# A change to a kernel

A Trainium2 kernel in raw Bass. Each change is traced through the code before it is run; then its result is given, and at the end why.

## The inputs

From the reference program:

~~~python
kernel_name = 'mk_cond_seq_d2_seqx_r2_1871d7'
~~~

The reference program's inputs, by name, type and shape:

~~~text
x: float32 [8, 512, 576]
cond_1152: float32 [8, 576]
L0_cond_W_qkv: float32 [576, 1728]
L0_cond_b_qkv: float32 [1728]
L0_cond_W_proj: float32 [576, 576]
L0_cond_b_proj: float32 [576]
L0_cond_W_fc1: float32 [576, 2304]
L0_cond_b_fc1: float32 [2304]
L0_cond_W_fc2: float32 [2304, 576]
L0_cond_b_fc2: float32 [576]
L0_cond_W_ada: float32 [576, 3456]
L0_cond_b_ada: float32 [3456]
L1_cond_P: float32 [576, 64]
L1_cond_W: float32 [2016, 576]
L1_cond_b: float32 [2016]
~~~

## The kernel

This version passes the check below. Parts that the changes do not touch are left out, as marked.

~~~python
import concourse.bass as bass
import numpy as np
from concourse import mybir
from contextlib import ExitStack
BATCH, TOKENS, C = 8, 512, 576
HEADS = 16
HD = C // HEADS
FF = 4 * C
RANK = 64
PAR = 128
KT = 4
REM = C - KT * PAR
HALF = C // 2
TT = TOKENS // PAR
# ... lines 15 to 18 left out
for _n in range(1, 13):
# ... lines 20 to 27 left out
RING = 4
# ... lines 29 to 39 left out
MOVES = {(s, p): 0 for s in range(RING) for p in range(2)}
MOVES_AFTER = []
for _t in range(QK_TILES):
    for _h, _k, _r, _n, _p in pieces(_t):
        MOVES[_h % RING, _t % 2] += 3
# ... lines 45 to 47 left out
SLOTS = TT * HEADS
EARLY_QK = 3
FIRST_SLOT = [(0, ("v", 1, 0)), (2, ("v", 1, 1)), (4, ("qk", 3)), (6, ("v", 1, 2)), (7, ("tr", 0)), (9, ("p", 0, 0)),
              (11, ("p", 0, 1)), (11, ("tr", 1)), (12, ("qk", 4)), (14, ("p", 1, 0)), (15, ("qk", 5)), (17, ("p", 1, 1)),
              (19, ("tr", 2)), (20, ("v", 1, 3)), (21, ("p", 2, 0)), (22, ("p", 2, 1)), (23, ("tr", 3)), (24, ("qk", 6)),
# ... lines 53 to 58 stand in the diff
MAX_LEAD = 10
STAT_SLOT, INVERT_SLOT, NORM_SLOT = 36, 39, 40
LOAD_SLOT, RESIDUAL_SLOT = 32, 48
EARLY = 5
EARLY_SLOT = 28
ACT_LAG, DVE_LAG = 1, 1
ELIM_SLOT = {TT * _h: _h for _h in range(HEADS)}
# ... lines 66 to 71 stand in the diff
    return not isinstance(b, int) or 0 <= b * SLOTS + n < BATCH * SLOTS
PARTS_AT = {n: [] for n in range(SLOTS)}
ENDS_AT = {n: [] for n in range(-2, SLOTS)}
POS, _uses = {}, 0
for _n, _u in FIRST_SLOT:
    _two = _u[0] in ("v", "qk", "p")
    _last = _n + (_two and _u not in IN_ONE_SLOT)
    for _part in range(2 if _two else 1):
        PARTS_AT[min(_n + _part, _last)].append((_u, _part))
# ... lines 81 to 85 left out
for _it in range(-1, BATCH + 1):
    for _n, _u in FIRST_SLOT:
        if 0 <= _it + shift(_u) < BATCH:
            G_TABLE[_it, _u] = _g
# ... lines 90 to 96 stand in the diff
def g_use(it, unit):
    return G_TABLE[it, unit] if isinstance(it, int) else it * G_ALL + (G_SHIFT + POS[unit])
def g_bank(it, unit):
    return (G_TABLE[it, unit] if isinstance(it, int) else POS[unit]) % 2
def build(nc, x, cond_t, w_ada, b_ada, w_qk, b_qk, w_v, b_v, w_proj, b_proj, w_fc1, b_fc1, w_fc2,
# ... lines 102 to 108 stand in the diff
    def sb(ctx, name, shape, dt=fp32):
        return ctx.enter_context(nc.sbuf_tensor(name, shape, dt))
    def f32(ap):
        return ap.bitcast(fp32)
    def alone(engine):
        engine.nop(nofuse=True)
    with every:
        PB = [every.enter_context(nc.psum_tensor(f"bank{i}", [PAR, 512], fp32)) for i in range(8)]
        ident = sb(every, "ident", [PAR, PAR])
        adaT = sb(every, "adaT", [PAR, 4, KT + 1, BATCH])
        siluT = sb(every, "siluT", [PAR, KT + 1, BATCH])
        chol = sb(every, "chol", [RANK, 3 * RANK])
        lu = sb(every, "lu", [RANK, RANK])
        dcol = sb(every, "dcol", [RANK, 1])
        scol = sb(every, "scol", [RANK, 1])
        invroot = sb(every, "invroot", [RANK, 1])
        below = sb(every, "below", [RANK, RANK])
# ... lines 126 to 166 left out
        def load_x(engine, b):
            engine.dma_start(xln[:, :, :].unsqueeze(1), xb[bass.ds(b, 1)].rearrange("o p t c -> p o t c")).then_inc(x_in, 16)
# ... lines 169 to 176 left out
        def invert(pool, b):
            pool.wait_ge(mv_done, TT * (b + 1))
            alone(pool)
            pool.tensor_scalar(rstd[:, 0, :], mv[:, :, 1], LN_EPS, None, ALU.add).then_inc(rstd_step, 1)
            pool.wait_ge(rstd_step, 2 * b + 1)
            pool.tensor_tensor(rstd[:, 1, :], rstd[:, 0, :], mhalf[:, :], ALU.pow).then_inc(rstd_step, 1)
        def normalise(dve, b, tt):
            dve.wait_ge(rstd_step, 2 * b + 2)
            dve.tensor_scalar(xln[:, tt, :], xln[:, tt, :], mv[:, tt, 0:1], rstd[:, 1, tt:tt + 1],
                              ALU.subtract, ALU.mult).then_inc(ln_norm, 1)
        with nc.Block() as block:
# ... lines 188 to 206 left out
            def _(pool):
                load_x(pool, 0)
                pool.memset(ident[:, :], 0.0).then_inc(const_ready, 1)
                pool.memset(below[:, :], 0.0).then_inc(const_ready, 1)
                pool.memset(dcol[:, :], 0.0).then_inc(const_ready, 1)
# ... lines 212 to 237 left out
            def _(dve):
# ... lines 239 to 243 left out
                for t in range(KT + 1):
                    dve.tensor_scalar(bvb[:, t, :], bvb[:, t, :], bv[:, t:t + 1], None, ALU.mult).then_inc(bvb_done, 1)
                dve.wait_ge(g_mm, 1)
                dve.wait_ge(const_ready, 6)
                dve.tensor_copy(chol[:, 0:RANK], PB[5][0:RANK, 0:RANK]).then_inc(chol_init, 1)
                dve.tensor_copy(chol[:, RANK:2 * RANK], ident[0:RANK, 0:RANK]).then_inc(chol_init, 1)
                dve.tensor_copy(chol[:, 2 * RANK:3 * RANK], ptop[:, :]).then_inc(chol_init, 1)
                for tt in range(TT):
                    statistics(dve, 0, tt)
                def split_lo(i):
                    src, dst, n, t = STAGES[i]
                    dve.wait_ge(hi_done, i + 1)
                    if t < KT:
                        dve.tensor_tensor(dst[:, KT + t, :], stage[i % 3][:, 0:n], f32(dst[:, t, :]), ALU.subtract).then_inc(lo_done, 1)
                    else:
                        dve.tensor_tensor(dst[REM:PAR, 2 * KT, :], stage[i % 3][0:REM, 0:n], f32(dst[0:REM, 2 * KT, :]), ALU.subtract).then_inc(lo_done, 1)
                dve.wait_ge(bada_in, 16)
                for i, (c0, n) in enumerate(ADA_CHUNKS):
                    dve.wait_ge(ada_mm, i + 1)
                    dve.tensor_tensor(ada[:, c0:c0 + n], PB[i % 2][0:BATCH, 0:n], bada[:, c0:c0 + n], ALU.add).then_inc(ada_rows, 1)
# ... lines 264 to 269 left out
                for j in range(4):
                    for rows, f0, f1 in ((PAR, 0, KT), (REM, KT, KT + 1)):
                        dve.tensor_scalar(adaT[0:rows, j, f0:f1, :],
                                          PB[4][0:rows, 40 * j + 8 * f0:40 * j + 8 * f1].rearrange("p (f b) -> p f b", b=BATCH),
                                          float(j % 2), None, ALU.add).then_inc(adaT_done, 1)
# ... lines 275 to 277 left out
                for half in range(2):
                    dve.tensor_tensor(beff[:, half * HALF:(half + 1) * HALF], PB[2 + half][:, 0:HALF],
                                      bproj[:, half * HALF:(half + 1) * HALF], ALU.add).then_inc(beff_done, 1)
# ... lines 281 to 285 left out
                dve.tensor_tensor(bias2[32:33, :], beff[32:33, :], f32(bhi[32:33, :]), ALU.subtract).then_inc(beff_done, 1)
# ... lines 287 to 320 left out
        acts = ExitStack()
        hT = sb(acts, "hT", [PAR, A_PARTS, TOKENS], fp32r)
        vv = sb(acts, "vv", [PAR, TT, HEADS, 2 * HD + 1], fp32r)
        qkhi = [sb(acts, f"qkhi{i}", [PAR, TOKENS], fp32r) for i in range(2)]
        qklo = [sb(acts, f"qklo{i}", [PAR, TOKENS], fp32r) for i in range(2)]
        qs = [sb(acts, f"qs{i}", [MROW + 1, TOKENS], fp32r) for i in range(RING)]
        ks = [sb(acts, f"ks{i}", [MROW + 1, TOKENS], fp32r) for i in range(RING)]
        negm = [sb(acts, f"negm{i}", [PAR, TT]) for i in range(2)]
        mrow = [sb(acts, f"mrow{i}", [TT, PAR], fp32r) for i in range(2)]
        pf = [sb(acts, f"pf{i}", [PAR, TOKENS]) for i in range(2)]
        phi = [sb(acts, f"phi{i}", [PAR, TOKENS], fp32r) for i in range(2)]
        plo = [sb(acts, f"plo{i}", [PAR, TOKENS], fp32r) for i in range(2)]
        ots = [sb(acts, f"ots{i}", [2 * HD + 1, TOKENS]) for i in range(2)]
        recip = [sb(acts, f"recip{i}", [PAR, TT]) for i in range(2)]
        oraw = [sb(acts, f"oraw{i}", [PAR, TT, HD]) for i in range(2)]
        early = sb(acts, "early", [PAR, TT, EARLY * HD])
        oo = sb(acts, "oo", [PAR, TT, C])
        aT = sb(acts, "aT", [PAR, A_PARTS, PAR], fp32r)
# ... lines 339 to 345 stand in the diff
            small[:, i:i + 1] for i in range(9))
# ... lines 347 to 353 stand in the diff
        qk_hi = sem("qk_hi")
        moved = {(s, p): sem(f"moved{s}{p}") for s in range(RING) for p in range(2)}
        m_full, m_read, mT, mrow_done = sem("m_full"), sem("m_read"), sem("mT"), sem("mrow_done")
        mrow_in = [sem("mrow_in0"), sem("mrow_in1")]
        s_full, exp_f, exp_hi, p_lo, pv = sem("s_full"), sem("exp_f"), sem("exp_hi"), sem("p_lo"), sem("pv")
        ot_done, oT, recip_done, o_read, o_norm = sem("ot_done"), sem("oT"), sem("recip_done"), sem("o_read"), sem("o_norm")
        early_moved = sem("early_moved")
        ax_full, ax_free = sem("ax_full"), sem("ax_free")
# ... lines 362 to 368 stand in the diff
                for n in range(SLOTS):
                    slot(b, n)
            with engine.Fori(1, BATCH - 1) as b:
# ... lines 372 to 380 left out
        def v_use(b, half, tt):
            return g_use(b - shift(("v", half, tt)), ("v", half, tt))
        with nc.Block() as block:
            @block.sync
            def _(sp):
                for key in MOVES:
                    sp.sem_inc(moved[key], 16)
                sp.wait_ge(fixed, CONSTANTS)
                def slot(b, n):
                    for _, t in [u for u in units(b, ENDS_AT[n]) if u[0] == "qk"]:
                        bt = b + shift(("qk", t))
                        sp.wait_ge(g_free, g_use(b, ("qk", t)) + 3)
                        seen = set()
                        for h, is_k, r, rows, p0 in pieces(t):
                            if h not in seen:
                                if is_there(bt, TT * (h - RING)):
                                    sp.wait_ge(s_full, bt * SLOTS + TT * (h - RING + 1))
                                seen.add(h)
                            hi, lo = qkhi[t % 2][p0:p0 + rows, :], qklo[t % 2][p0:p0 + rows, :]
                            dst = (ks if is_k else qs)[h % RING]
                            for j, part in enumerate((hi, hi, lo) if is_k else (hi, lo, hi)):
                                sp.dma_start(f32(dst[j * HD + r:j * HD + r + rows, :]), f32(part)).then_inc(moved[h % RING, t % 2], 16)
                run(sp, slot)
            @block.gpsimd
            def _(pool):
                pool.memset(minus1[:, :], -1.0).then_inc(fixed, 1)
                pool.sem_inc(xo_done, 2)
# ... lines 408 to 439 stand in the diff
                    pool.wait_ge(elim, base + 1)
                    pool.tensor_tensor(invroot[:, :], dcol[:, :], mhalf[0:RANK, 0:1], ALU.pow).then_inc(elim, 1)
# ... lines 442 to 484 stand in the diff
                        pool.wait_ge(x1_out, 16 * TT * (b - 1))
                    load_x(pool, b)
                def load_residual(b):
                    if not isinstance(b, int) or b < BATCH - 1:
                        pool.wait_ge(g_full, g_use(b, ("ln", KT)) + 1)
                    if isinstance(b, int) and b == BATCH - 1:
                        pool.wait_ge(x1_out, 16 * TT * b)
                    pool.dma_start(xln[:, :, :].unsqueeze(1), xb[bass.ds(b, 1)].rearrange("o p t c -> p o t c")).then_inc(r_in, 16)
                    if not isinstance(b, int) or b >= 1:
                        pool.wait_ge(g_free, g_use(b, ("p", TT - 1, 1)) + 3)
                    pool.dma_start(gate[:, :], ada_d[bass.ds(b, 1), 2 * C:3 * C].partition_broadcast(PAR)).then_inc(gate_in, 16)
                def divide(b, n):
                    h = (n // TT - 1) % HEADS
                    pool.wait_ge(o_read, b * HEADS + n // TT + 1)
# ... lines 499 to 502 left out
                    else:
                        if h == EARLY and (not isinstance(b, int) or b >= 1):
                            pool.wait_ge(g_full, g_use(b, ("tr", TT - 1)) + 1)
                        head = oo[:, :, h * HD:(h + 1) * HD]
                    pool.tensor_tensor(head, oraw[h % 2][:, :, :], recip[h % 2][:, :].unsqueeze(2).to_broadcast([PAR, TT, HD]), ALU.mult).then_inc(o_norm, 1)
                def add_x(b, it, qt):
                    pool.wait_ge(r_in, 16 * (b + 1))
                    pool.wait_ge(g_free, g_use(it, ("p", qt, 1)) + 3)
                    pool.tensor_tensor(xln[:, qt, :], xln[:, qt, :], xo[qt % 2][:, :], ALU.add).then_inc(xo_done, 1)
                    pool.wait_ge(xo_done, b * TT + qt + 3)
                    pool.dma_start(x1b[bass.ds(b, 1), :, qt, :].rearrange("o p c -> p o c"), xln[:, qt, :].unsqueeze(1)).then_inc(x1_out, 16)
                def slot(b, n, phase):
                    if n % TT == 3 and is_there(b, n - TT):
# ... lines 516 to 519 left out
                    if n == LOAD_SLOT and has_next(b):
                        load_next_x(b + 1)
                    if n == INVERT_SLOT and has_next(b):
                        invert(pool, b + 1)
# ... lines 524 to 530 stand in the diff
                with pool.Fori(1, BATCH // 2) as b:
                    for n in range(SLOTS):
                        slot(b, n, 0)
                turn_to_signs()
# ... lines 535 to 542 left out
            def _(act):
                act.sem_inc(ot_done, 1)
                act.sem_inc(mrow_done, 1)
                def hT_his(it, f):
                    act.wait_ge(modulated, (it + 1) * (KT + 1) + f + 1)
                    bank = G[g_bank(it, ("ln", f))]
# ... lines 549 to 553 left out
                def v_his(it, half, tt):
                    u = ("v", half, tt)
                    act.wait_ge(g_full, g_use(it, u) + 1)
                    act.activation(vv[:, tt, 8 * half:8 * half + 8, 0:HD], G[g_bank(it, u)][:, 0:HALF].rearrange("p (h d) -> p h d", d=HD), ACT.Copy).then_inc(v_hi, 1)
                def qk_his(it, t):
                    u = ("qk", t)
                    b = it + shift(u)
                    act.wait_ge(g_full, g_use(it, u) + 1)
# ... lines 562 to 565 left out
                    act.activation(qkhi[t % 2][:, :], G[g_bank(it, u)][:, :], ACT.Identity, bias=bqk[:, t:t + 1]).then_inc(qk_hi, 1)
                def a_his(it, qt):
# ... lines 568 to 571 left out
                    act.wait_ge(g_full, g_use(it, u) + 1)
                    act.activation(aT[0:REM, 2 * KT, :], G[g][0:REM, 0:PAR], ACT.Copy).then_inc(a_hi, 1)
                    act.activation(aT[REM:PAR, 2 * KT, :], G[g][0:REM, 0:PAR], ACT.Copy).then_inc(a_hi, 1)
# ... lines 575 to 587 left out
                def copy_mrow(b, h):
                    act.wait_ge(mT, b * HEADS + h + 1)
                    if is_there(b, TT * (h - 2)):
                        act.wait_ge(mrow_in[h % 2], b * (8 * HEADS) + 16 * (h // 2))
                    act.activation(mrow[h % 2][:, :], XM, ACT.Copy).then_inc(mrow_done, 1)
                def move_mrow(b, h):
                    act.wait_ge(mrow_done, b * HEADS + h + 2)
                    act.dma_start(f32(qs[h % RING][MROW:MROW + 1, :]), f32(mrow[h % 2][:, :])).then_inc(mrow_in[h % 2], 16)
                def move_early(b):
                    act.wait_ge(o_norm, b * HEADS + EARLY + 2)
                    if not isinstance(b, int) or b >= 1:
                        act.wait_ge(g_full, g_use(b, ("tr", TT - 1)) + 1)
                    act.activation(oo[:, :, 0:EARLY * HD], early[:, :, :], ACT.Copy).then_inc(early_moved, 1)
                def slot(b, n):
# ... lines 602 to 605 left out
                    if (n + 5) % TT == 0 and is_there(b, n + 5):
                        copy_mrow(b, (n + 5) // TT)
                    if (n + 4) % TT == 0 and is_there(b, n + 4):
                        move_mrow(b, (n + 4) // TT)
                    if n == EARLY_SLOT and is_there(b, 0):
# ... lines 611 to 622 left out
            @block.vector
            def _(dve):
                for i in range(RING):
# ... lines 626 to 631 stand in the diff
                def modulate(it, f):
                    rows = PAR if f < KT else REM
                    bank = G[g_bank(it, ("ln", f))][0:rows, :]
                    dve.wait_ge(g_full, g_use(it, ("ln", f)) + 1)
                    dve.tensor_scalar(bank, bank, adaT[0:rows, 1, f, bass.ds(it + 1, 1)], adaT[0:rows, 0, f, bass.ds(it + 1, 1)],
                                      ALU.mult, ALU.add).then_inc(modulated, 1)
                def hT_los(it, f):
# ... lines 639 to 642 left out
                    dve.tensor_tensor(part, G[g_bank(it, ("ln", f))][0:rows, :], f32(hi), ALU.subtract).then_inc(g_free, 1)
                def v_los(it, half, tt):
# ... lines 645 to 647 left out
                    dve.tensor_tensor(heads[:, :, HD + 1:2 * HD + 1], G[g_bank(it, u)][:, 0:HALF].rearrange("p (h d) -> p h d", d=HD),
                                      f32(heads[:, :, 0:HD]), ALU.subtract).then_inc(g_free, 1)
                def qk_los(it, t):
                    u = ("qk", t)
                    dve.wait_ge(qk_hi, (it + shift(u)) * QK_TILES + t + 1)
                    dve.scalar_tensor_tensor(qklo[t % 2][:, :], G[g_bank(it, u)][:, :], bqk[:, t:t + 1], f32(qkhi[t % 2][:, :]),
                                             ALU.add, ALU.subtract).then_inc(g_free, 1)
                def a_los(it, qt):
                    g = g_bank(it, ("tr", qt))
                    dve.wait_ge(a_hi, 3 * ((it - 1) * TT + qt) + 1)
                    dve.tensor_tensor(aT[:, KT:2 * KT, :], XA, f32(aT[:, 0:KT, :]), ALU.subtract).then_inc(ax_free, 1)
                    dve.wait_ge(a_hi, 3 * ((it - 1) * TT + qt) + 3)
                    dve.tensor_tensor(aT[0:REM, A_PARTS - 1, :], G[g][0:REM, 0:PAR], f32(aT[0:REM, 2 * KT, :]),
                                      ALU.subtract).then_inc(g_free, 1)
                def gated(it, qt, half):
                    u = ("p", qt, half)
                    if half == 0:
                        dve.wait_ge(gate_in, 16 * it)
                        dve.wait_ge(xo_done, (it - 1) * TT + qt + 1)
# ... lines 667 to 672 stand in the diff
                        dve.wait_ge(mT, b * HEADS + m // TT - 1)
                    dve.tensor_reduce(negm[m // TT % 2][:, m % TT:m % TT + 1], M[m % 2][:, :], AX.X, ALU.max, negate=True).then_inc(m_read, 1)
                def p_los(b, n):
                    dve.wait_ge(exp_f, b * SLOTS + n + 1)
                    dve.wait_ge(exp_hi, b * SLOTS + n + 1)
                    if is_there(b, n - 2):
                        dve.wait_ge(pv, b * SLOTS + n - 1)
                    dve.tensor_tensor(plo[n % 2][:, :], pf[n % 2][:, :], f32(phi[n % 2][:, :]), ALU.subtract).then_inc(p_lo, 1)
                def read_o(b, n):
                    ho, i = b * HEADS + n // TT - 1, (n // TT - 1) % 2
# ... lines 683 to 688 left out
                    dve.tensor_reduce(oraw[i][:, :, :], pair, AX.X, ALU.add).then_inc(o_read, 1)
                def slot(b, n):
                    if is_there(b, n + MAX_LEAD - 1):
                        row_max(b, n + MAX_LEAD - 1)
                    if is_there(b, n):
                        p_los(b, n)
                    if n % TT == 2 and is_there(b, n - TT):
                        read_o(b, n)
                    for u in units(b, ENDS_AT.get(n - DVE_LAG, [])):
# ... lines 698 to 701 left out
                        if u[0] == "qk":
                            qk_los(b, u[1])
                        if u[0] == "tr":
# ... lines 705 to 710 stand in the diff
                    if STAT_SLOT <= n < STAT_SLOT + TT and has_next(b):
                        statistics(dve, b + 1, n - STAT_SLOT)
                    if NORM_SLOT <= n < NORM_SLOT + TT // 2 and has_next(b):
# ... lines 714 to 717 left out
            def _(pe):
                pe.sem_inc(oT, 2)
                pe.wait_ge(fixed, CONSTANTS)
# ... lines 721 to 724 left out
                def transpose_x(it, f):
                    rows = PAR if f < KT else REM
                    u = ("ln", f)
                    pe.wait_ge(g_free, g_use(it, u) + 1)
                    alone(pe)
# ... lines 730 to 733 left out
                    mm.then_inc(g_full, 1)
                def v_tile(it, half, tt, part):
                    u = ("v", half, tt)
                    if part == 0:
                        pe.wait_ge(g_free, g_use(it, u) + 1)
# ... lines 739 to 741 left out
                    if part == 1:
                        mm.then_inc(g_full, 1)
                def qk_tile(it, t, part):
                    u = ("qk", t)
                    if part == 0:
                        if t == 0:
                            pe.wait_ge(g_free, g_use(it, ("ln", KT)) + 3)
                        pe.wait_ge(g_free, g_use(it, u) + 1)
# ... lines 750 to 752 left out
                    if part == 1:
                        mm.then_inc(g_full, 1)
                def transpose_out(it, qt):
                    u = ("tr", qt)
                    g = g_bank(it, u)
                    if qt == 0:
                        pe.wait_ge(o_norm, it * HEADS + 2)
                        pe.wait_ge(early_moved, it)
                    pe.wait_ge(o_read, it * HEADS + (TR_SLOT[qt] // TT + 1 if is_there(it, 0) else 1))
                    if is_there(it, TR_SLOT[qt] + 5):
                        pe.wait_ge(mrow_done, it * HEADS + (TR_SLOT[qt] + 5) // TT + 2)
                    for f in range(KT):
                        mm = pe.transpose(XA[:, f, :], oo[:, qt, f * PAR:(f + 1) * PAR], ident[:, :])
                    mm.then_inc(ax_full, 1)
                    pe.wait_ge(g_free, g_use(it, u) + 1)
                    alone(pe)
                    pe.transpose(G[g][0:REM, 0:PAR], oo[:, qt, KT * PAR:C], ident[:, :]).then_inc(g_full, 1)
                def project(it, qt, half, part):
                    u = ("p", qt, half)
                    cols = slice(half * HALF, (half + 1) * HALF)
                    bank = G[g_bank(it, u)][:, 0:HALF]
                    if part == 0:
                        pe.wait_ge(g_free, g_use(it, u) + 1)
                        if half == 0:
                            pe.wait_ge(ax_free, (it - 1) * TT + qt + 1)
                            pe.wait_ge(g_free, g_use(it, ("tr", qt)) + 3)
                        pe.matmul(bank, ones33[:, :], bias2[:, cols], start=True, stop=False)
                    for (w, a, rows), _, last in halves(part, PASSES):
# ... lines 781 to 786 stand in the diff
                        for (ring, parity), total in MOVES.items():
                            count = MOVES_AFTER[last_tile(h)][ring, parity]
                            if ring == h % RING and count:
# ... lines 790 to 792 left out
                    pe.matmul(M[m % 2][:, :], qs[h % RING][0:STACK, qt * PAR:(qt + 1) * PAR], ks[h % RING][0:STACK, :],
                              start=True, stop=True).then_inc(m_full, 1)
                def transpose_max(b, h):
                    pe.wait_ge(m_read, b * SLOTS + TT * (h + 1) + 2)
                    pe.wait_ge(mrow_done, b * HEADS + h + 1)
                    if is_there(b, TT * (h - 3)):
                        pe.wait_ge(o_read, b * HEADS + h - 1)
                    pe.transpose(XM, negm[h % 2][:, :], ident[:, :]).then_inc(mT, 1)
                def scores(b, m):
                    h, kt = m // TT % HEADS, m % TT
                    if kt == 0:
                        pe.wait_ge(mrow_in[h % 2], b * (8 * HEADS) + 16 * (m // TT // 2 + 1))
                    if is_there(b, m - 2):
                        pe.wait_ge(exp_f, b * SLOTS + m - 1)
                    pe.matmul(S[m % 2][:, :], ks[h % RING][:, kt * PAR:(kt + 1) * PAR], qs[h % RING][:, :],
                              start=True, stop=True).then_inc(s_full, 1)
                def values(b, n):
                    h, kt = n // TT, n % TT
                    if kt == 0:
                        pe.wait_ge(ot_done, b * HEADS + h + 1)
                    if h % 8 == 0:
                        pe.wait_ge(g_free, v_use(b, h // 8, kt) + 3)
# ... lines 815 to 818 left out
                def transpose_o(b, n):
# ... lines 820 to 822 left out
                    if is_there(b, n + 3):
                        pe.wait_ge(mrow_done, b * HEADS + (n + 3) // TT + 2)
                    for _, qt in [u for u in units(b, ENDS_AT[n - 2] if n > 1 else []) if u[0] == "tr"]:
                        pe.wait_ge(ax_free, (b - 1) * TT + qt + 1)
                    for qt in range(TT):
                        mm = pe.transpose(X[:, qt * OW:qt * OW + 2 * HD + 1], ots[i][:, qt * PAR:(qt + 1) * PAR],
                                          ident[0:2 * HD + 1, 0:2 * HD + 1])
                    mm.then_inc(oT, 1)
                def slot(b, n):
                    if (n + 5) % TT == 0 and is_there(b, n + 5):
                        transpose_max(b, (n + 5) // TT)
                    if n % TT == 1 and is_there(b, n - TT):
                        transpose_o(b, n)
                    if is_there(b, n + MAX_LEAD):
                        scores_for_max(b, n + MAX_LEAD)
                    if is_there(b, n + 2):
                        scores(b, n + 2)
                    for u, part in PARTS_AT[n]:
# ... lines 841 to 846 left out
                        if u[0] == "qk":
                            qk_tile(b, u[1], part)
                        if u[0] == "tr":
# ... lines 850 to 855 stand in the diff
        acts.close()
        attn.close()
        FT = FF // PAR
# ... lines 859 to 881 left out
        def chunk_normalise(dve, n, tt):
            dve.wait_ge(rstd2_step, 2 * (n * CT + tt) + 2)
            dve.tensor_scalar(xa[:, :], xa[:, :], mv2[:, 0:1], rstd2[:, 1:2], ALU.subtract, ALU.mult).then_inc(ln2, 1)
        def chunk_invert(pool, n, tt):
# ... lines 886 to 888 left out
            pool.tensor_scalar(rstd2[:, 0:1], mv2[:, 1:2], LN_EPS, None, ALU.add).then_inc(rstd2_step, 1)
# ... lines 890 to 938 left out
        with nc.Block() as block:
# ... lines 940 to 968 left out
            def _(pool):
# ... lines 970 to 978 left out
                for n, (src, hi, lo, rows) in enumerate(WS):
# ... lines 980 to 982 left out
                    pool.tensor_tensor(lo, wst[n % NS][0:rows, :], f32(hi), ALU.subtract).then_inc(wlo, 1)
# ... lines 984 to 992 left out
            def _(dve):
# ... lines 994 to 1006 left out
                for half in range(2):
                    dve.tensor_scalar(UT[:, half * HALF:(half + 1) * HALF], PB[3 + half][0:RANK, 0:HALF], su[:, 0:1], None, ALU.mult).then_inc(ut_done, 1)
# ... lines 1009 to 1016 left out
                dve.tensor_reduce(sq_sum[:, :], y1[:, :, :], AX.X, ALU.add).then_inc(rmm_in, 1)
# ... lines 1018 to 1028 left out
                dve.tensor_scalar(nskew[:, :, :], skew[:, :, :], -1.0, None, ALU.mult).then_inc(rmm_in, 1)
# ... lines 1030 to 1051 left out
                dve.tensor_tensor(flat(od), flat(od), PB[7][0:RANK, :], ALU.add).then_inc(rmm_in, 1)
                dve.wait_ge(rmm, 7)
                dve.tensor_tensor(flat(R), flat(ev), PB[5][0:RANK, :], ALU.add).then_inc(sq_done, 1)
                dve.tensor_tensor(flat(RT), flat(ev), PB[5][0:RANK, :], ALU.subtract).then_inc(sq_done, 1)
                dve.sem_inc(sq_done, 2)
                with dve.Fori(0, SQUARINGS) as k:
                    dve.wait_ge(sq_done, 4 * k + 4)
                    dve.tensor_copy(take[:, :], over[:, bass.ds(k, 1), :].rearrange("p o b -> p (o b)")).then_inc(take_set, 1)
# ... lines 1060 to 1069 left out
                dve.tensor_tensor(flat(R), flat(R), flat(eye8), ALU.subtract).then_inc(sq_done, 1)
# ... lines 1071 to 1077 left out
            def _(pe):
                pe.transpose(PB[2][0:RANK, 0:RANK], chol[:, RANK:2 * RANK], ident[0:RANK, 0:RANK]).then_inc(linv_mm, 1)
# ... lines 1080 to 1092 left out
                def products(bank, left, right, done, batches=range(BATCH)):
                    for b in batches:
                        at = b - batches[0]
# ... lines 1096 to 1138 left out
        Y, F, G = PB[0:4], PB[4:6], PB[6:8]
        EXTRAS = {1: ("t", 0), 2: ("z", 0), 3: ("o", 0), 4: ("t", 1), 5: ("z", 1), 6: ("o", 1), 9: ("ln", 0), 13: ("ln", 1)}
# ... lines 1141 to 1169 left out
        with nc.Block() as block:
            @block.sync
            def _(sp):
# ... lines 1173 to 1178 left out
                def chunk(b, j):
                    n = b * NC + j
                    bn, first = (b, (j + 1) * CT) if j + 1 < NC else (b + 1, 0)
                    if chunk_exists(n + 1) and chunk_exists(n):
                        sp.dma_start(load_xa(n + 1, 0), x1c[bass.ds(bn, 1), :, first, :].rearrange("o p c -> p o c")).then_inc(xa_in, 16)
                    if j == 0 and chunk_exists(n):
# ... lines 1185 to 1189 left out
                        sp.dma_start(gate2[:, :], ada_d[bass.ds(b, 1), 5 * C:6 * C].partition_broadcast(PAR)).then_inc(gate2_in, 16)
# ... lines 1191 to 1194 left out
                        sp.dma_start(ecur[:, 0:KT, :].unsqueeze(1), e_d[bass.ds(b, 1), :, 0:KT * RANK].rearrange("o p (f e) -> p o f e", e=RANK)).then_inc(e_in, 16)
                        sp.dma_start(ecur[0:REM, KT, :].unsqueeze(1), e_d[bass.ds(b, 1), 0:REM, KT * RANK:(KT + 1) * RANK].rearrange("o p e -> p o e")).then_inc(e_in, 16)
                    if chunk_exists(n - 1):
                        bp, jp = (b, j - 1) if j else (b - 1, NC - 1)
                        sp.wait_ge(out_done, 2 * CT * n)
                        sp.dma_start(outc[bass.ds(bp, 1), :, jp * CT:(jp + 1) * CT, :].rearrange("o p t c -> p o t c"), xs[:, :, :].unsqueeze(1)).then_inc(xs_out, 16)
                        sp.wait_ge(xs_out, 16 * n)
                        alone(sp)
                    if chunk_exists(n):
                        sp.dma_start(xs[:, :, :].unsqueeze(1), x1c[bass.ds(b, 1), :, j * CT:(j + 1) * CT, :].rearrange("o p t c -> p o t c")).then_inc(xs_in, 16)
                    if chunk_exists(n + 1):
                        sp.dma_start(load_xa(n + 1, 1), x1c[bass.ds(bn, 1), :, first + 1, :].rearrange("o p c -> p o c")).then_inc(xa_in, 16)
# ... lines 1207 to 1232 left out
            def _(act):
                def chunk(b, j):
                    n = b * NC + j
                    for ft in range(FT):
# ... lines 1237 to 1243 left out
                        unit = EXTRAS.get(ft - 1)
# ... lines 1245 to 1255 left out
            def _(dve):
# ... lines 1257 to 1271 left out
                def modulate(it, bn, tt):
                    unit = ("ln", tt)
                    for f in range(KT + 1):
                        rows, bank = (PAR, G[K_POS[unit] % 2]) if f < KT else (REM, G[(K_POS[unit] + 1) % 2])
                        at = bank[0:rows, f % KT * PAR:(f % KT + 1) * PAR]
# ... lines 1277 to 1280 left out
                def split_h(n, j, tt):
                    unit = ("ln", tt)
# ... lines 1283 to 1310 left out
                def chunk(b, j):
                    n = b * NC + j
                    bn = b if j + 1 < NC else b + 1
                    for ft in range(FT):
# ... lines 1315 to 1322 left out
                        unit = EXTRAS.get(ft - 1)
# ... lines 1324 to 1328 left out
                        unit = EXTRAS.get(ft - 2)
# ... lines 1330 to 1439 left out
    for name, shape in (("ada_d", (BATCH, 6 * C)), ("x1_d", (BATCH, TOKENS, C)), ("rot_d", (BATCH, RANK * RANK)),
                        ("e_d", (BATCH, PAR, (KT + 1) * RANK))):
# ... lines 1442 to 1452 left out
~~~

## The check

Each version is built for the chip and then run in the instruction-level simulator with its race detector on. The run must end, and the outputs must be finite and agree with the reference within bounds. A version can fail by a data race, a semaphore race, a deadlock, NaN or inf, wrong values, a read of memory that it has not written, or a refusal by the build. The simulator fills memory that was never written with NaN and refuses most reads of bytes that still belong to an earlier tile. The race detector takes semaphore waits and drains, with what follows from them, as order. Queue order serves between TensorE's matmuls and transposes, except in the row-tile case below; on another engine it does not order a compute instruction's write after an earlier compute instruction's read, whatever the distance. It also counts as data races, when nothing orders them, two engines on one PSUM bank and 32-partition quadrant, reads included; two matmuls from different row tiles of one tiling mode into one bank and quadrant; and two Pool instructions in which different Q7 cores both read or both write the same 16 partitions, the cores being counted from each operand's start partition. A wait on an engine's compute instruction covers its earlier compute instructions. Most reads of SBUF or PSUM bytes last written under another tensor's name are refused, padding included.

## Change 1, to the kernel above

~~~diff
--- before.py
+++ after.py
@@ -53,6 +53,8 @@
               (26, ("p", 3, 0)), (28, ("p", 3, 1)), (31, ("qk", 7)), (36, ("qk", 8)), (41, ("ln", 0)), (42, ("ln", 1)),
               (43, ("ln", 2)), (44, ("ln", 3)), (45, ("ln", 4)), (48, ("qk", 0)), (50, ("v", 0, 0)), (52, ("qk", 1)),
               (54, ("v", 0, 1)), (57, ("v", 0, 2)), (59, ("qk", 2)), (61, ("v", 0, 3))]
+BROADCAST_SLOT = {h: TT * h + 1 for h in range(HEADS)}
+FIRST_SLOT = sorted(FIRST_SLOT + [(_n, ("el", _h)) for _h, _n in BROADCAST_SLOT.items()], key=lambda unit: unit[0])
 IN_ONE_SLOT = [("v", 1, 2), ("v", 1, 3), ("p", 0, 1), ("p", 1, 0), ("p", 2, 0), ("p", 2, 1)]
 TR_SLOT = [_n for _n, _u in FIRST_SLOT if _u[0] == "tr"]
 assert all(_n % TT == TT - 1 for _n in TR_SLOT)
@@ -66,6 +68,8 @@
 def shift(unit):
     if unit[0] in ("tr", "p"):
         return -1
+    if unit[0] == "el":
+        return 0
     early = {"ln": True, "v": unit[1] == 0, "qk": unit[1] < EARLY_QK}[unit[0]]
     return 1 if early else 0
 def is_there(b, n):
@@ -90,7 +94,7 @@
             _g += 1
 G_SHIFT = G_TABLE[1, FIRST_SLOT[0][1]] - G_ALL
 assert G_ALL % 2 == 0 and G_SHIFT % 2 == 0
-for _it in range(0, BATCH):
+for _it in range(0, BATCH - 1):
     for _n, _u in FIRST_SLOT:
         if (_it, _u) in G_TABLE and (_it > 0 or shift(_u) > 0):
             assert G_TABLE[_it, _u] == _it * G_ALL + G_SHIFT + POS[_u]
@@ -102,7 +106,6 @@
           b_fc2, p_cols, p_rows, w_rot, ada_d, x1_d, rot_d, e_d, out):
     fp32, fp32r = mybir.dt.float32, mybir.dt.float32r
     ALU, ACT, AX = mybir.AluOpType, mybir.ActivationFunctionType, mybir.AxisListType
-    ADD_ALL = bass.bass_isa.ReduceOp.add
     every = ExitStack()
     def sem(name):
         return every.enter_context(nc.semaphore(name))
@@ -339,7 +342,9 @@
         gate = sb(acts, "gate", [PAR, C])
         xo = [sb(acts, f"xo{i}", [PAR, C]) for i in range(2)]
         ones33 = sb(acts, "ones33", [33, PAR], fp32r)
-        masked = sb(acts, "masked", [RANK, 3 * RANK])
+        masked_row = sb(acts, "masked", [PAR, 3 * RANK])
+        masked = masked_row[0:RANK, :]
+        ones128 = sb(acts, "ones128", [PAR, PAR])
         prow = sb(acts, "prow", [RANK, 3 * RANK])
         small = sb(acts, "small", [RANK, 9])
         inv, factor, minus1, sign, placed, onehot, neg, column, pivot = (
@@ -347,7 +352,7 @@
         G, M, S, O = PB[0:2], PB[2:4], PB[4:6], PB[6]
         OW = 2 * HD + 2
         X, XM, XA = PB[7][:, 0:TT * OW], PB[7][0:TT, 0:PAR], PB[7][:, :].rearrange("p (f t) -> p f t", t=PAR)
-        CONSTANTS = RING + 3
+        CONSTANTS = RING + 5
         modulated, hT_hi = sem("modulated"), sem("hT_hi")
         g_full, g_free = sem("g_full"), sem("g_free")
         v_hi = sem("v_hi")
@@ -362,7 +367,7 @@
         a_hi = sem("a_hi")
         gate_in, r_in, xo_done, x1_out = sem("gate_in"), sem("r_in"), sem("xo_done"), sem("x1_out")
         fixed = sem("fixed")
-        elim = sem("elim")
+        elim, row_masked = sem("elim"), sem("row_masked")
         x1b = x1_d.rearrange("b (t p) c -> b p t c", p=PAR)
         def run(engine, slot):
             for b in (-1, 0):
@@ -408,32 +413,31 @@
                 pool.sem_inc(o_norm, 2)
                 pool.sem_inc(elim, 1)
                 pool.wait_ge(fixed, CONSTANTS)
-                CHOLESKY_OPS, LU_OPS, TURN_OPS = 10, 15, 2
-                def cholesky_step(k):
-                    base = k * CHOLESKY_OPS
+                CHOLESKY_OPS, LU_OPS, TURN_OPS = 8, 13, 2
+                def mask_row(k, base, matrix):
                     pool.wait_ge(elim, base + 1)
                     alone(pool)
                     pool.tensor_copy(onehot[:, :], ident[0:RANK, bass.ds(k, 1)]).then_inc(elim, 1)
                     pool.tensor_copy(neg[:, :], below[:, bass.ds(k, 1)]).then_inc(elim, 1)
-                    pool.tensor_copy(column[:, :], chol[:, bass.ds(k, 1)]).then_inc(elim, 1)
-                    base = base + 3
-                    pool.wait_ge(elim, base + 1)
-                    alone(pool)
-                    pool.tensor_scalar(masked[:, :], chol[:, :], onehot[:, :], None, ALU.mult).then_inc(elim, 1)
-                    pool.wait_ge(elim, base + 2)
-                    alone(pool)
-                    pool.partition_all_reduce(prow[:, :], masked[:, :], RANK, ADD_ALL).then_inc(elim, 1)
-                    pool.tensor_tensor(dcol[:, :], dcol[:, :], masked[:, bass.ds(k, 1)], ALU.add).then_inc(elim, 1)
+                    pool.tensor_copy(column[:, :], matrix[:, bass.ds(k, 1)]).then_inc(elim, 1)
                     pool.wait_ge(elim, base + 4)
                     alone(pool)
+                    pool.tensor_scalar(masked[:, 0:matrix.shape[1]], matrix[:, :], onehot[:, :], None, ALU.mult).then_inc(row_masked, 1)
+                def cholesky_mask(k):
+                    mask_row(k, k * CHOLESKY_OPS, chol)
+                def cholesky_step(k, b, h):
+                    base = k * CHOLESKY_OPS + 3
+                    pool.wait_ge(g_free, g_use(b, ("el", h)) + 3)
+                    alone(pool)
+                    pool.tensor_tensor(dcol[:, :], dcol[:, :], masked[:, bass.ds(k, 1)], ALU.add).then_inc(elim, 1)
                     pool.tensor_tensor(inv[:, :], prow[:, bass.ds(k, 1)], minus1[:, :], ALU.pow).then_inc(elim, 1)
-                    pool.wait_ge(elim, base + 5)
+                    pool.wait_ge(elim, base + 3)
                     alone(pool)
                     pool.tensor_scalar(factor[:, :], column[:, :], inv[:, :], neg[:, :], ALU.mult, ALU.mult).then_inc(elim, 1)
-                    pool.wait_ge(elim, base + 6)
+                    pool.wait_ge(elim, base + 4)
                     alone(pool)
                     pool.tensor_scalar(masked[:, :], prow[:, :], factor[:, :], None, ALU.mult).then_inc(elim, 1)
-                    pool.wait_ge(elim, base + 7)
+                    pool.wait_ge(elim, base + 5)
                     pool.tensor_tensor(chol[:, :], chol[:, :], masked[:, :], ALU.add).then_inc(elim, 1)
                 def turn_to_signs():
                     base = RANK * CHOLESKY_OPS
@@ -442,43 +446,33 @@
                     pool.wait_ge(elim, base + 2)
                     alone(pool)
                     pool.tensor_scalar(lu[:, :], chol[:, 2 * RANK:3 * RANK], invroot[:, :], None, ALU.mult).then_inc(elim, 1)
-                def sign_step(k):
-                    base = k * LU_OPS + RANK * CHOLESKY_OPS + TURN_OPS
+                SIGNS = RANK * CHOLESKY_OPS + TURN_OPS
+                def sign_mask(k):
+                    mask_row(k, k * LU_OPS + SIGNS, lu)
+                def sign_step(k, b, h):
+                    base = k * LU_OPS + SIGNS + 3
                     rows = masked[:, 0:RANK]
-                    pool.wait_ge(elim, base + 1)
+                    pool.wait_ge(g_free, g_use(b, ("el", h)) + 3)
                     alone(pool)
-                    pool.tensor_copy(onehot[:, :], ident[0:RANK, bass.ds(k, 1)]).then_inc(elim, 1)
-                    pool.tensor_copy(neg[:, :], below[:, bass.ds(k, 1)]).then_inc(elim, 1)
-                    pool.tensor_copy(column[:, :], lu[:, bass.ds(k, 1)]).then_inc(elim, 1)
-                    base = base + 3
-                    pool.wait_ge(elim, base + 1)
-                    alone(pool)
-                    pool.tensor_scalar(rows, lu[:, :], onehot[:, :], None, ALU.mult).then_inc(elim, 1)
+                    pool.tensor_copy(pivot[:, :], prow[:, bass.ds(k, 1)]).then_inc(elim, 1)
                     pool.wait_ge(elim, base + 2)
                     alone(pool)
-                    pool.partition_all_reduce(prow[:, 0:RANK], rows, RANK, ADD_ALL).then_inc(elim, 1)
+                    pool.tensor_scalar(sign[:, :], pivot[:, :], 0.0, -2.0, ALU.is_ge, ALU.mult).then_inc(elim, 1)
                     pool.wait_ge(elim, base + 3)
                     alone(pool)
-                    pool.tensor_copy(pivot[:, :], prow[:, bass.ds(k, 1)]).then_inc(elim, 1)
-                    base = base + 1
-                    pool.wait_ge(elim, base + 3)
-                    alone(pool)
-                    pool.tensor_scalar(sign[:, :], pivot[:, :], 0.0, -2.0, ALU.is_ge, ALU.mult).then_inc(elim, 1)
+                    pool.tensor_scalar(sign[:, :], sign[:, :], 1.0, None, ALU.add).then_inc(elim, 1)
                     pool.wait_ge(elim, base + 4)
-                    alone(pool)
-                    pool.tensor_scalar(sign[:, :], sign[:, :], 1.0, None, ALU.add).then_inc(elim, 1)
+                    pool.tensor_tensor(inv[:, :], pivot[:, :], sign[:, :], ALU.subtract).then_inc(elim, 1)
                     pool.wait_ge(elim, base + 5)
-                    pool.tensor_tensor(inv[:, :], pivot[:, :], sign[:, :], ALU.subtract).then_inc(elim, 1)
-                    pool.wait_ge(elim, base + 6)
                     pool.tensor_tensor(inv[:, :], inv[:, :], minus1[:, :], ALU.pow).then_inc(elim, 1)
                     pool.tensor_tensor(placed[:, :], onehot[:, :], sign[:, :], ALU.mult).then_inc(elim, 1)
-                    pool.wait_ge(elim, base + 8)
+                    pool.wait_ge(elim, base + 7)
                     pool.tensor_tensor(scol[:, :], scol[:, :], placed[:, :], ALU.add).then_inc(elim, 1)
                     pool.tensor_scalar(factor[:, :], column[:, :], inv[:, :], neg[:, :], ALU.mult, ALU.mult).then_inc(elim, 1)
-                    pool.wait_ge(elim, base + 10)
+                    pool.wait_ge(elim, base + 9)
                     alone(pool)
                     pool.tensor_scalar(rows, prow[:, 0:RANK], factor[:, :], None, ALU.mult).then_inc(elim, 1)
-                    pool.wait_ge(elim, base + 11)
+                    pool.wait_ge(elim, base + 10)
                     pool.tensor_tensor(lu[:, :], lu[:, :], rows, ALU.add).then_inc(elim, 1)
                 def load_next_x(b):
                     if not isinstance(b, int) or b >= 2:
@@ -524,7 +518,11 @@
                     if n == RESIDUAL_SLOT and is_there(b, 0):
                         load_residual(b)
                     if n in ELIM_SLOT and is_there(b, 0):
-                        (sign_step if phase else cholesky_step)((b - phase * (BATCH // 2)) * HEADS + ELIM_SLOT[n])
+                        h = ELIM_SLOT[n]
+                        (sign_mask if phase else cholesky_mask)((b - phase * (BATCH // 2)) * HEADS + h)
+                    if n - 3 in ELIM_SLOT and is_there(b, 0):
+                        h = ELIM_SLOT[n - 3]
+                        (sign_step if phase else cholesky_step)((b - phase * (BATCH // 2)) * HEADS + h, b, h)
                 for b in (-1, 0):
                     for n in range(SLOTS):
                         slot(b, n, 0)
@@ -626,6 +624,8 @@
                     dve.memset(f32(ks[i][:, :]), 1.0).then_inc(fixed, 1)
                 dve.memset(f32(vv[:, :, :, :]), 1.0).then_inc(fixed, 1)
                 dve.memset(f32(ones33[:, :]), 1.0).then_inc(fixed, 1)
+                dve.memset(ones128[:, :], 1.0).then_inc(fixed, 1)
+                dve.memset(masked_row[:, :], 0.0).then_inc(fixed, 1)
                 dve.sem_inc(g_free, 2)
                 dve.sem_inc(m_read, 2)
                 dve.sem_inc(o_read, 1)
@@ -667,6 +667,10 @@
                     cols = slice(half * HALF, (half + 1) * HALF)
                     dve.wait_ge(g_full, g_use(it, u) + 1)
                     dve.tensor_tensor(xo[qt % 2][:, cols], G[g_bank(it, u)][:, 0:HALF], gate[:, cols], ALU.mult).then_inc(g_free, 1)
+                def take_row(it, h):
+                    u = ("el", h)
+                    dve.wait_ge(g_full, g_use(it, u) + 1)
+                    dve.tensor_copy(prow[:, :], G[g_bank(it, u)][0:RANK, 0:3 * RANK]).then_inc(g_free, 1)
                 def row_max(b, m):
                     dve.wait_ge(m_full, b * SLOTS + m + 1)
                     if m % TT == 0 and is_there(b, m - 2 * TT):
@@ -705,6 +709,8 @@
                             a_los(b, u[1])
                         if u[0] == "p":
                             gated(b, u[1], u[2])
+                        if u[0] == "el":
+                            take_row(b, u[1])
                     for u in units(b, ENDS_AT.get(n - DVE_LAG - 1, [])):
                         if u[0] == "ln":
                             hT_los(b, u[1])
@@ -781,6 +787,12 @@
                         mm = pe.matmul(bank, aT[0:rows, a, :], wp[0:rows, w, cols], start=False, stop=last)
                     if part == 1:
                         mm.then_inc(g_full, 1)
+                def broadcast_row(it, h):
+                    u = ("el", h)
+                    pe.wait_ge(g_free, g_use(it, u) + 1)
+                    pe.wait_ge(row_masked, it * HEADS + h + 1)
+                    alone(pe)
+                    pe.matmul(G[g_bank(it, u)][:, 0:3 * RANK], ones128[:, :], masked_row[:, :], start=True, stop=True).then_inc(g_full, 1)
                 def scores_for_max(b, m):
                     h, bm = m // TT % HEADS, b + m // SLOTS
                     if m % TT == 0:
@@ -850,6 +862,8 @@
                             transpose_out(b, u[1])
                         if u[0] == "p":
                             project(b, u[1], u[2], part)
+                        if u[0] == "el":
+                            broadcast_row(b, u[1])
                     if is_there(b, n):
                         values(b, n)
                 run(pe, slot)
~~~

### Trace

1. Hunks in order.
- `BROADCAST_SLOT` adds 16 `("el", h)` units at slots 4h+1, merged by stable sort. They consume `G` banks (PB[6], PB[7] are not both involved: `G = PB[0:2]`), `g_full` and `g_free`.
- `shift` returns 0 for el.
- The table assertion loop stops one iteration sooner, and `ADD_ALL` goes.
- `masked` becomes rows 0:64 of `masked_row` [128, 192]. `ones128` is new. `CONSTANTS` goes from RING+3 to RING+5. `row_masked` is new.
- Pool splits each elimination step into a mask (slot 4h) and a step (slot 4h+3). The op counts become 8 and 13.
- DVE adds two memsets and `take_row`. PE adds `broadcast_row`.

2. Constants. Before: RING `ks` memsets, `vv`, `ones33` and `minus1` make RING+3. Two DVE memsets make RING+5. PE and Pool both wait `fixed` for `CONSTANTS`, so `masked_row` rows 64..127 are zero and `ones128` is written before the first matmul. The operands are fp32 in SBUF, and the output is 192 fp32, 768 bytes of one 2 KiB bank. DVE evacuates PSUM to SBUF, which is legal.

3. Cholesky counts. `mask_row` makes three `elim` increments (base+4 with the seed). The step then has dcol, inv, factor, masked and chol, five more, total 8. Inside, with base' = base+3: factor waits base'+3 (dcol and inv done), masked waits base'+4, chol waits base'+5. Each reaches exactly the operation before it. Step k=1 begins at elim 9, as `base + 1` says.

4. LU counts. After three come pivot, sign, sign, inv, inv, placed, scol, factor, rows, lu: ten, total 13. Waits +2, +3, +4, +5 follow pivot, sign, sign, inv. +7 covers inv and placed, +9 covers scol and factor, +10 covers rows. These agree.

5. Is `masked` overwritten while PE reads it? The step waits `g_free` at use+3, which is meant to follow `take_row` and so the matmul. Columns 64:192 during LU hold old finite products, and `prow` there is unused. That stands only if the `g_free` count means what it says, which needs frees to come in the order of use.

6. Table. A full iteration has 8 v, 9 qk, 4 tr, 8 p, 5 ln and 16 el, or 50 units. Iteration −1 has 12, iteration 0 has 22+16=38. So `G_TABLE[1, first]` = 50 and `G_SHIFT` = 0, both even. Iteration 7 lacks the early units before later el units, which accounts for the shorter assertion. Integer iterations use the table directly.

7. Are frees in order of use? With two seeded, use g waits `g_free` g+1, meaning g−1 frees. This is sound only if uses up to g−2 are those freed. DVE frees most units in the loop over `ENDS_AT.get(n - DVE_LAG, [])`, but ln is freed by `hT_los` in the later loop over `n - DVE_LAG - 1`. An el beside an ln can therefore be freed first.

8. Iteration 0, slots 41 and 42. Order of use: ln0 = g, el10 = g+1, ln1 = g+2, ln2 = g+3, ln3 = g+4, ln4 = g+5, el11 = g+6. Bank parity puts ln0 and ln1 in one bank. In the old order ln0 and ln1 had different banks.
PE in slot 42 runs `pe.wait_ge(g_free, g_use(it, u) + 1)` for ln1, needing g+1 frees. All g earlier units are freed, and DVE slot 42 issues `take_row(0, 10)`, supplying the missing one. `hT_los(0)` comes only in DVE slot 43. PE may thus transpose ln1 over ln0's bank.

9. Does anything else hold PE back from ln0's readers? ACT's `hT_his` for ln0 waits `modulated` and reads that bank. `take_row` waits on `g_full`, and `broadcast_row` waits on `row_masked`. Neither follows ACT's read.
PE's `scores(b, 44)` waits `exp_f` through exp 42. Whether ACT issues the ln0 copy before exp 42 is in lines left out. The mrow calls of the printed ACT slot stand before the later left-out group, where the copies could be. If the copy follows the exp, nothing puts the PE write after the ACT read of that bank and quadrant. DVE's `modulate` of ln1 would also write where ACT reads.
DVE's own `hT_los(0)` follows `modulate(ln1)` in its queue, so it reads ln1's data in place of ln0's, whatever ACT does.

10. Slot 45. el11 = g+6 waits for g+5 frees. By then el10, ln0, ln1 and ln2 are freed, g+4 in all. DVE slot 46 handles `ENDS_AT[45]` first: `take_row(0, 11)` waits for the broadcast. The free of ln3 is in the second loop, behind it. PE waits for DVE and DVE for PE. If execution reaches here, it stops for ever.

11. Other inversions. p(0,0) spans slots 9 and 10 while el2 sits whole in slot 9. `take_row` in DVE slot 10 frees el2 before `gated` reads p(0,0) in slot 11. p(0,1), in p(0,0)'s bank, then needs only that count. PE's write can meet DVE's PSUM read unordered, from iteration 1. The same shape occurs with p(1,1)/el4 at 17, v(0,2)/el14 at 57 and v(0,3)/el15 at 61.

12. Weighing. The counts on `elim`, the constants and the operands hold. The shared `g_free` count does not identify a bank once el units are freed ahead of older ones. The earliest consequence is in iteration 0, slot 42: PE overwrites ln0's bank with no order after ACT's read, subject to the unseen ACT placement. Three slots later the wait cycle of step 10 is certain if nothing stopped the run. A detector that works while the simulator runs should meet the PSUM race first, so a data race is forecast, with deadlock the close alternative.

Verdict before the run: it fails with a data race (chance of passing: 3 in 100).

### Result

The version failed with a data race.

~~~text
PsumBankConflict: PSUM bank conflict (core 0): Activation READ(bank0) and the earlier DVE WRITE(bank0) both use PSUM bank 0, partitions 0-31, and nothing orders them: the earlier instruction is DVE instruction #243 and engine Activation is only synchronized with DVE instructions through #240.
Prior Instruction I-6372 : DVE TensorScalarPtr wait:S[g_full]>=35 out=[dt.float32@bank0_set:[[512, 128], [1, 512]]] in=[dt.float32@bank0_set:[[512, 128], [1, 512]], dt.float32@adaT_set+49:[[160, 128], [1, 1]], dt.float32@adaT_set+9:[[160, 128], [1, 1]]] op0=AluOpType.mult reverse0=False op1=AluOpType.add reverse1=False apply_transpose=False is_tensor_scalar_addr=False is_scalar_tensor_tensor=False is_tensor_tensor_scan=False negate_second_output=False  update:S[modulated]++1
Current Instruction I-4348 : ACT Activation wait:S[modulated]>=6 out=[dt.float32r@hT_set:[[5120, 128], [1, 512]]] in=[dt.float32@bank0_set:[[512, 128], [1, 512]], 0, 1, 0] func=ActivationFunctionType.Copy  update:S[hT_hi]++1
~~~

## Trying a fix

Steps 8 and 9 found it. `modulated>=6` is ACT's read of ln0 (use 32), and `g_full>=35` is the DVE `modulate` of ln1 (use 34), both in bank0. el10, use 33, stands between them. Steps 10 and 11 name the same slip elsewhere.

~~~diff
--- before.py
+++ after.py
@@ -54,6 +54,6 @@
               (43, ("ln", 2)), (44, ("ln", 3)), (45, ("ln", 4)), (48, ("qk", 0)), (50, ("v", 0, 0)), (52, ("qk", 1)),
               (54, ("v", 0, 1)), (57, ("v", 0, 2)), (59, ("qk", 2)), (61, ("v", 0, 3))]
-BROADCAST_SLOT = {h: TT * h + 1 for h in range(HEADS)}
-FIRST_SLOT = sorted(FIRST_SLOT + [(_n, ("el", _h)) for _h, _n in BROADCAST_SLOT.items()], key=lambda unit: unit[0])
+BROADCAST_SLOT = {h: TT * h + (3 if h == 11 else 1) for h in range(HEADS)}
+FIRST_SLOT = sorted([(_n, ("el", _h)) for _h, _n in BROADCAST_SLOT.items()] + FIRST_SLOT, key=lambda unit: unit[0])
 IN_ONE_SLOT = [("v", 1, 2), ("v", 1, 3), ("p", 0, 1), ("p", 1, 0), ("p", 2, 0), ("p", 2, 1)]
 TR_SLOT = [_n for _n, _u in FIRST_SLOT if _u[0] == "tr"]
~~~

On a tie el now precedes the unit that starts in its slot, so uses 9, 17, 41, 57 and 61 fill and free in order. el11 moves to slot 47, freed in DVE slot 48 after ln4 in 47. ln1 in slot 42 needs el10, freed in DVE slot 42. The totals of 50 stay. Pool slot 47 now waits for DVE slot 48; a wait in left-out lines, or a second fault hidden so far, is the risk. Chance of passing: 82 in 100.

The patched version passed the check.

The run confirms the patch as a whole: no race, no deadlock, values within bounds. It was not run on a chip. It cures the fault by restoring the order of frees, and keeps the whole change. It gives up lead for one row: Pool's step in slot 47 needs DVE slot 48. "uses 9, 17, 41, 57 and 61" are slots, not uses. Slot 21 ties too. No run tested either line alone.

## Why change 1 failed

The deciding rule comes from the code: `g_free` is one running count, so `g_use + 1` protects a bank only if units are freed in order of use.

Before the change ln0 and ln1 were neighbours in that order and so had different banks, and the ln units, all with the same longer lag, were freed in order.

A chip would be harmed too. `hT_los` of ln0 stands behind `modulate` of ln1 and subtracts from ln1's data. The Trainium skill's page "PSUM — Partial Sum Buffer" also makes two engines on one bank and quadrant at once a hardware error with wrong reads.

The trace in hindsight. The forecast was right. Step 8 decided it, and step 9 named the reported pair. Step 12 put PE's overwrite first; that write comes before the reported DVE write in the same chain.

Step 9 left ACT's order open because of left-out lines; the result shows the ln0 read unordered with the reported DVE write.

Step 10's deadlock recounts correctly: el11 needs g+5 frees, and g+4 exist before `take_row` blocks DVE. It was not run; the patched version removes it by moving el11 to slot 47. The inversions of step 11 at slots 9, 17, 57 and 61 were not run either; the patched version puts el first in those slots.

To carry over. When a unit joins a bank rotation guarded by one shared free count, list the order of use beside the order in which the reader frees, taking in units with a longer lag or two slots. Unless another wait orders the reader first, an inversion lets the count release the wrong bank, or it closes a wait cycle.
